# A change to a kernel

A Trainium2 kernel in raw Bass for eight cores. Each change is traced through the code before it is run; then its result is given, and at the end why.

## The inputs

From the reference program:

~~~python
kernel_name = 'mk_recurrent_d1_jaxref_2048_e7dc9e'
def setup_inputs(seed: int = 0):
    np.random.seed(seed)
    _w = jnp.asarray
    def _L0_attn_setup():
        import jax, jax.numpy as jnp
        import numpy as np
        import math
        DIM = 2048
        NUM_HEADS = 32
        HEAD_DIM = DIM // NUM_HEADS
        SEQ_LEN = 2048
        BATCH = 2
        ROPE_BASE = 10000.0
        def apply_rope(inputs, positions):
            head_dim = inputs.shape[-1]
            fraction = 2.0 * jnp.arange(head_dim // 2, dtype=inputs.dtype) / head_dim
            timescale = ROPE_BASE ** fraction
            sinusoid = positions[:, None] / timescale[None, None, :]
            sinusoid = sinusoid[..., None]
            sin = jnp.sin(sinusoid)
            cos = jnp.cos(sinusoid)
            first, second = jnp.split(inputs, 2, axis=-1)
            return jnp.concatenate([first * cos - second * sin, second * cos + first * sin], axis=-1)
        key = jax.random.key(seed)
        ks = jax.random.split(key, 9)
        s = 0.02
        inp = {'x': jax.random.normal(ks[0], (BATCH, SEQ_LEN, DIM), dtype=jnp.float32), 'wq_w': jax.random.normal(ks[1], (DIM, DIM), dtype=jnp.float32) * s, 'wq_b': jnp.zeros((DIM,), dtype=jnp.float32), 'wk_w': jax.random.normal(ks[2], (DIM, DIM), dtype=jnp.float32) * s, 'wk_b': jnp.zeros((DIM,), dtype=jnp.float32), 'wv_w': jax.random.normal(ks[3], (DIM, DIM), dtype=jnp.float32) * s, 'wv_b': jnp.zeros((DIM,), dtype=jnp.float32), 'wo_w': jax.random.normal(ks[4], (DIM, DIM), dtype=jnp.float32) * s, 'wo_b': jnp.zeros((DIM,), dtype=jnp.float32)}
        return inp
    _L0_attn_in = _L0_attn_setup()
    def _L0_ffn_setup():
        import jax, jax.numpy as jnp
        import numpy as np
        EPS = 1e-08
        def _quantize(w):
            gamma = jnp.mean(jnp.abs(w))
            return jnp.clip(jnp.round(w / (gamma + EPS)), -1.0, 1.0)
        def _bitlinear(x, w):
            return jnp.matmul(x, _quantize(w).T)
        key = jax.random.key(seed)
        k1, k2, k3, k4 = jax.random.split(key, 4)
        d, h = (2048, 5632)
        x = jax.random.normal(k1, (4, 2048, d), dtype=jnp.float32)
        w1 = jax.random.normal(k2, (h, d), dtype=jnp.float32)
        w2 = jax.random.normal(k3, (h, d), dtype=jnp.float32)
        w3 = jax.random.normal(k4, (d, h), dtype=jnp.float32)
        return {'x': x, 'w1': w1, 'w2': w2, 'w3': w3}
    _L0_ffn_in = _L0_ffn_setup()
    _d = {
        "L0_attn_x": _L0_attn_in["x"],
        "L0_attn_wq_w": _L0_attn_in["wq_w"],
        "L0_attn_wq_b": _L0_attn_in["wq_b"],
        "L0_attn_wk_w": _L0_attn_in["wk_w"],
        "L0_attn_wk_b": _L0_attn_in["wk_b"],
        "L0_attn_wv_w": _L0_attn_in["wv_w"],
        "L0_attn_wv_b": _L0_attn_in["wv_b"],
        "L0_attn_wo_w": _L0_attn_in["wo_w"],
        "L0_attn_wo_b": _L0_attn_in["wo_b"],
        "L0_ffn_w1": _L0_ffn_in["w1"],
        "L0_ffn_w2": _L0_ffn_in["w2"],
        "L0_ffn_w3": _L0_ffn_in["w3"],
    }
    _x0 = _d["L0_attn_x"]
    _d["L0_attn_x"] = jax.random.normal(jax.random.fold_in(jax.random.key(seed), 1), (8, 2048, 2048), dtype=_x0.dtype)
    del _x0
    return _d
~~~

## The kernel

This version passes the check below. Parts that the changes do not touch are left out, as marked.

~~~python
import contextlib
import math
import numpy as np
import ml_dtypes
import concourse.bass as bass
import concourse.mybir as mybir
from concourse.bass_utils import run_bass_kernel_spmd
F32 = mybir.dt.float32
BF16 = mybir.dt.bfloat16
AF = mybir.ActivationFunctionType
ALU = mybir.AluOpType
AX = mybir.AxisListType
# ... lines 13 to 19 left out
        self.LT = L // 128
        self.DT = self.D // 128
        self.HT = H // 128
        self.OC = self.D // 512
        self.QB = L // 512
def build_nc(cfg: Cfg):
    L, D, H, NH = cfg.L, cfg.D, cfg.H, cfg.NH
    LT, DT, HT, OC, QB = cfg.LT, cfg.DT, cfg.HT, cfg.OC, cfg.QB
    NPR = NH // 2
    NSG = NPR // 2
    VT = LT // 2
# ... lines 31 to 34 left out
    wqk = nc.dram_tensor("wqk", [NPR * 128, DT * 256], F32, kind="ExternalInput")
    wv = nc.dram_tensor("wv", [NSG * 128, DT * 256], F32, kind="ExternalInput")
    wo = nc.dram_tensor("wo", [OC * 128, DT * 512], F32, kind="ExternalInput")
    w1 = nc.dram_tensor("w1", [H, D], F32, kind="ExternalInput")
    w2 = nc.dram_tensor("w2", [H, D], F32, kind="ExternalInput")
    w3 = nc.dram_tensor("w3", [H, D], F32, kind="ExternalInput")
    bqk_c = nc.dram_tensor("bqk", [128, 2 * NPR], F32, kind="ExternalInput")
# ... lines 42 to 48 stand in the diff
    s_sc = nc.dram_tensor("s_sc", [L, D], BF16, kind="Internal")
    hid_sc = nc.dram_tensor("hid_sc", [LT * 128, HT * 128], BF16, kind="Internal")
    def SEM(n):
# ... lines 52 to 62 stand in the diff
    O_TAB = O_ROPE + 12288
    O_EXP = O_TAB + 8192
    O_CS = O_EXP + 6144
    O_R = O_CS + 4096
    O_CTX = O_R + 2048
    O_GAM = O_CTX + 4096
    assert O_GAM + 8192 <= TOP
    nc.sbuf_top = O_XNT
    def SB(n, sh, dt):
# ... lines 72 to 78 stand in the diff
    gacc = SB("gacc", [128, 4 * HT + HT], F32)
    small = SB("small", [128, 96], F32)
    sel, gs, thv, nthv, epsb = small[:, 0:2], small[:, 2:5], small[:, 5:8], small[:, 8:11], small[:, 11:12]
    nm, nx, lnx, selx, mex = small[:, 12:16], small[:, 16:18], small[:, 18:19], small[:, 20:22], small[:, 22:24]
    negm = [small[:, 24:26], small[:, 26:28]]
# ... lines 84 to 92 stand in the diff
    Wqk = [AT(f"Wqk{i}", [128, DT * 256], BF16, O_WQK + 8192 * i) for i in range(2)]
    Wv = [AT(f"Wv{i}", [128, DT * 256], BF16, O_WV + 8192 * i) for i in range(2)]
    qT = [AT(f"qT{i}", [128, L], BF16, O_QK + 8192 * i) for i in range(2)]
    kT = [AT(f"kT{i}", [128, L], BF16, O_QK + 8192 * i + 4096) for i in range(2)]
    qe = [AT(f"qe{i}", [128, 1024], BF16, O_ROPE + 2048 * i) for i in range(2)]
# ... lines 98 to 106 stand in the diff
    pc_at = [O_WQK, O_WQK + 4096, O_V0 + 16384, O_V0 + 20480, O_WQK + 8192, O_WQK + 12288, O_TAB, O_TAB + 4096,
             O_ROPE, O_ROPE + 4096, O_ROPE + 8192, O_GAM, O_GAM + 4096, O_QK, O_QK + 4096]
    piece = [AT(f"piece{i}", [128, L], BF16, pc_at[i]) for i in range(NPR - 1)]
    bob = AT("bob", [128, D], BF16, O_V1)
    stile = [AT(f"stile{i}", [128, 512], BF16, O_V1 + 4096 + 1024 * i) for i in range(4)]
    stg = [AT(f"stg{i}", [128, DT * 128], F32, O_V1 + (8192, 16384, 0)[i]) for i in range(3)]
    wb = [AT(f"wb{i}", [128, DT * 128], BF16, (O_QK + 8192, O_QK + 12288, O_EXP, O_CS)[i]) for i in range(4)]
# ... lines 114 to 128 left out
    with contextlib.ExitStack() as ps_a:
        sc = [ps_a.enter_context(nc.psum_tensor(f"sc{i}", [128, 1024], F32)) for i in range(2)]
        psc = ps_a.enter_context(nc.psum_tensor("psc", [128, 1024], F32))
        R = [ps_a.enter_context(nc.psum_tensor(f"ring{i}", [128, 512], F32)) for i in range(2)]
    with contextlib.ExitStack() as ps_b:
        pstr = [ps_b.enter_context(nc.psum_tensor(f"pstr{i}", [128, 1024], BF16)) for i in range(4)]
# ... lines 135 to 137 left out
    with contextlib.ExitStack() as ps_d:
        po = [ps_d.enter_context(nc.psum_tensor(f"po{i}", [128, 1024], F32)) for i in range(4)]
    d_cst, d_sel, d_bqk = SEM("d_cst"), SEM("d_sel"), SEM("d_bqk")
    d_x = [SEM(f"d_x{i}") for i in range(3)]
    d_tab = SEM("d_tab")
    d_wqk = [SEM("d_wqk0"), SEM("d_wqk1")]
    d_wv, d_bv = [SEM("d_wv0"), SEM("d_wv1")], [SEM("d_bv0"), SEM("d_bv1")]
# ... lines 145 to 150 stand in the diff
    d_st = [SEM(f"d_s_st{i}") for i in range(4)]
    d_stg = [SEM(f"d_stg{i}") for i in range(3)]
    d_g3 = [SEM("d_g3_0"), SEM("d_g3_1")]
    d_w3s = [SEM("d_w3s0"), SEM("d_w3s1")]
    d_w3p = [SEM(f"d_w3p{i}") for i in range(4)]
# ... lines 156 to 162 stand in the diff
    a_qk, v_ro, g_sq = SEM("a_qk_evicted"), SEM("v_rope"), SEM("g_square")
    v_v, v_nr, v_nx, a_ln, v_sel = SEM("v_v"), SEM("v_norm"), SEM("v_normmax"), SEM("a_lognorm"), SEM("v_sel")
    a_m, v_neg = SEM("a_bound"), SEM("v_bound")
    p_sc, a_ex, v_mk, p_av = SEM("p_scores"), SEM("a_exp"), SEM("v_masked"), SEM("p_context")
    v_cs, a_r, v_cx = SEM("v_ctx_copied"), SEM("a_reciprocal"), SEM("v_ctx")
    v_gr, v_gs, p_th, v_th = SEM("v_gamma"), SEM("v_gamma_sum"), SEM("p_threshold"), SEM("v_threshold")
    v_o = SEM("v_oproj")
    p_f1, p_f2 = SEM("p_x1"), SEM("p_x2")
# ... lines 171 to 184 stand in the diff
    user = [-1, -1]
    longs = [0]
    def new_item(kind, a, b):
        if NMM[kind] >= DT:
            bank = longs[0] % 2
            longs[0] += 1
        else:
            bank = longs[0] % 2
        ITEMS.append((kind, a, b))
        BANK.append(bank)
        PREV.append(user[bank])
        user[bank] = len(ITEMS) - 1
        return len(ITEMS) - 1
# ... lines 198 to 210 left out
    for (kind, b) in (("v", 5), ("n", 2), ("v", 6), ("n", 3), ("v", 7), ("m", 0)):
        startup_item(kind, 0, b)
    CHUNK = [[] for _ in range(NT)]
    ENDS = [[] for _ in range(NT + 9)]
    def place(item, m, t):
        if CHUNK[t] and CHUNK[t][-1][0] == item:
            CHUNK[t][-1] = (item, CHUNK[t][-1][1], m + 1)
        else:
            CHUNK[t].append((item, m, m + 1))
        if m + 1 == NMM[ITEMS[item][0]]:
            ENDS[t].append(item)
    def fill(base, seq, inside, steps):
        tot = sum(NMM[i[0]] * COST[i[0]] for i in list(seq) + list(inside.values()))
        k = 0
        for s in seq:
            item = new_item(*s)
            for m in range(NMM[s[0]]):
                place(item, m, base + k * steps // tot)
                k += COST[s[0]]
                if (s, m) in inside:
                    kind = inside[(s, m)][0]
                    short = new_item(*inside[(s, m)])
                    for mm in range(NMM[kind]):
                        place(short, mm, base + k * steps // tot)
                    k += NMM[kind] * COST[kind]
    for p in range(NPR - 1):
        P = p + 1
        g, vt = p // 2 + 1, VT // 2 * (p % 2)
# ... lines 239 to 263 stand in the diff
        IDX[("o", 0, O_IN)] if O_IN < LT else IDX[("o", 1, 0)], NIT))
    FIN = {item: i + 1 for i, item in enumerate(ended)}
    assert len(ended) == NIT and len(FIN) == NIT
    QKH = {}
    ORD = {}
    cnt = {"qk": 0, "v": 0, "n": 0, "m": 0, "g": 0, "o": 0}
    for item in ended:
        kind, a, b = ITEMS[item]
# ... lines 272 to 274 left out
        if kind in "qk":
            QKH[4 * a + 2 * (b // 2) + (kind == "k")] = cnt[c]
    ROPE_AT = [[] for _ in range(NT)]
    SQ_AT = [[] for _ in range(NT)]
# ... lines 279 to 292 stand in the diff
    NU = HT * 4
    NP = HT * 4
    NN = 2 * LT
# ... lines 296 to 302 left out
    def w3_piece(j):
        half, ht, q = j // (2 * HT), (j // 2) % HT, j % 2
# ... lines 305 to 312 left out
    def sp_program(e):
# ... lines 314 to 325 left out
        def gamma_load(j):
            if j >= 2:
                e.wait_ge(v_gr, j - 1)
# ... lines 329 to 337 stand in the diff
            e.dma_start(out=piece[i][:, :], in_=ctx_sc.ap()[i * 128:(i + 1) * 128, :]).then_inc(d_pc, 16)
        def s_store(u):
            oc, lt = u // LT, u % LT
# ... lines 341 to 352 left out
        def w3_load(j):
            ht, c0, _ = w3_piece(j)
            if j >= 2:
                e.wait_ge(v_q3, 2 * (j - 1))
            e.dma_start(out=w3s[j % 2][:, :],
                        in_=w3.ap()[ht * 128:(ht + 1) * 128, c0:c0 + 512]).then_inc(d_w3s[j % 2], 16)
        def hid_load(k):
            lt, half = (k // 2) % LT, k % 2
# ... lines 361 to 365 left out
            e.dma_start(out=hch[k % 3][:, :],
                        in_=hid_sc.ap()[lt * 128:(lt + 1) * 128,
                                        half * HH * 128:(half + 1) * HH * 128]).then_inc(d_hch[k % 3], 16)
        e.dma_start(out=cst[:, :], in_=cst_c.ap()).then_inc(d_cst, 16)
# ... lines 370 to 380 left out
        swap(2)
        swap(3)
# ... lines 383 to 391 stand in the diff
                for h in ROPE_AT[t]:
                    if h % 4 == 3 and h // 4 + 1 < NPR:
                        tab_load(h // 4 + 1)
# ... lines 395 to 432 stand in the diff
        e.wait_ge(p_it, NIT)
        for i in range(4):
            e.wait_ge(d_st[i], 16 * (OC * LT // 4))
# ... lines 436 to 456 left out
    def act_program(e):
        def evict_qk(item):
# ... lines 459 to 464 left out
            e.activation(qe[h % 2][:, (lb % 2) * 512:(lb % 2) * 512 + 512], R[BANK[item]][:, :], AF.Identity,
                         bias=bqk[:, c:c + 1]).then_inc(a_qk, 1)
        def log_norm(p):
# ... lines 468 to 470 left out
            e.activation(lnx[:, :], nx[:, 1:2], AF.Ln).then_inc(a_ln, 1)
        def bound(item):
            p = ITEMS[item][1]
            e.wait_ge(p_it, FIN[item])
            if p >= 1:
# ... lines 476 to 488 stand in the diff
        for (kind, a, b, item) in [("t0", 0, 0, 0)] + STARTUP:
            if kind in ("t", "t0"):
                lt = a + 1 if kind == "t" else 0
                if lt < LT:
# ... lines 493 to 495 left out
                    e.activation(std[lt % 2][:, :], mv[lt % 2][:, 1:2], AF.Sqrt, bias=epsb[:, :]).then_inc(a_sd, 1)
                if kind == "t":
                    for half in range(2):
                        e.wait_ge(p_tr, 2 * a + half + 1)
                        e.copy(bass.AP(XNT, (a // 4) * DT * 512 + half * 8 * 512 + (a % 4) * 128,
                                       [[DT * L, 128], [512, 8], [1, 128]]),
                               bass.AP(pstr[(a % 2) * 2 + half], 0,
                                       [[1024, 128], [128, 8], [1, 128]])).then_inc(a_xnt, 1)
            elif kind in "qk":
                evict_qk(item)
                if kind == "k" and b == 3:
                    e.preload_act_table_set("natural_log_exp_and_others")
# ... lines 508 to 535 stand in the diff
            e.dma_start(out=bass.AP(hid_sc, lb * 4 * 128 * HT * 128 + ht * 128,
# ... lines 537 to 543 stand in the diff
                e.wait_ge(v_hd, u - 1)
            e.activation(sgb[u % 2][:, :], px1[u % 4][:, :], AF.Sigmoid).then_inc(a_sg, 1)
# ... lines 546 to 571 left out
    def pe_program(e):
        def bank_free(item):
            if PREV[item] >= 0:
                kind = ITEMS[PREV[item]][0]
                sem = {"q": a_qk, "k": a_qk, "v": v_v, "n": v_nr, "m": a_m, "g": v_th, "o": v_o}[kind]
                e.wait_ge(sem, ORD[PREV[item]])
        def run_item(item, m0, m1):
            kind, a, b = ITEMS[item]
            ps = R[BANK[item]]
            if m0 == 0:
# ... lines 582 to 598 left out
                elif kind == "o":
                    if b == 0:
                        e.wait_ge(d_wo[a % 2], 64 * (a // 2 + 1))
                    if a == 0 and b == 0:
                        e.wait_ge(d_pc, 16 * (NPR - 1))
            for m in range(m0, m1):
                first, last = m == 0, m == NMM[kind] - 1
                if kind in "qk":
                    c = m * 256 + (128 if kind == "k" else 0)
                    ins = e.matmul(ps[:, :], Wqk[a % 2][:, c:c + 128],
                                   XNT[:, (b * DT + m) * 512:(b * DT + m) * 512 + 512], start=first, stop=last)
                elif kind == "v":
                    lt, dt = 2 * b + m // DT, m % DT
                    c = ((lt // 4) * DT + dt) * 512 + (lt % 4) * 128
                    ins = e.matmul(ps[:, (m // DT) * 256:(m // DT) * 256 + 256], XNT[:, c:c + 128],
                                   Wv[a % 2][:, dt * 256:(dt + 1) * 256], start=(dt == 0), stop=(dt == DT - 1))
                elif kind == "n":
                    ins = e.matmul(ps[m * 64:m * 64 + 64, :], bones, sq[m][:, (b % 2) * 512:(b % 2) * 512 + 512],
                                   start=True, stop=True)
                elif kind == "m":
                    ins = e.matmul(ps[:, 0:2], ones_f[:, :], selx[:, :], start=True, stop=True)
                elif kind == "g":
                    ins = e.matmul(ps[:, 0:2], ones_f[:, :], gs[:, 0:2], start=True, stop=True)
                else:
# ... lines 623 to 629 stand in the diff
                ins.then_inc(p_it, 1)
        e.wait_ge(d_cst, 16)
        e.wait_ge(v_ms, 3)
        for (kind, a, b, item) in STARTUP:
            if kind == "t":
# ... lines 635 to 637 left out
                for half in range(2):
                    for j in range(8):
                        dt = half * 8 + j
                        ins = e.transpose(pstr[(a % 2) * 2 + half][:, j * 128:(j + 1) * 128],
                                          xc[a % 2][:, dt * 128:(dt + 1) * 128], ident)
                    ins.then_inc(p_tr, 1)
# ... lines 644 to 684 stand in the diff
        for u in range(O_IN, OC * LT):
            run_item(IDX[("o", u // LT, u % LT)], 0, DT)
# ... lines 687 to 693 stand in the diff
                e.wait_ge(v_gs, 3)
                e.wait_ge(v_hd, u - 3)
                e.matmul(px2[u % 4][:, 0:1], ones_f[:, :], gs[:, 2:3], start=True, stop=True).then_inc(p_th, 1)
            for k, (pp, sem) in enumerate(((px1, p_f1), (px2, p_f2))):
# ... lines 698 to 704 left out
                for dt in range(DT):
                    ins = e.matmul(pp[u % 4][:, :], wb[i % 4][:, dt * 128:(dt + 1) * 128],
                                   XNT[:, (lb * DT + dt) * 512:(lb * DT + dt) * 512 + 512],
                                   start=(dt == 0), stop=(dt == DT - 1))
                ins.then_inc(sem, 1)
        for n in range(NN):
# ... lines 711 to 718 left out
            if n < NN - 1:
                for half in range(2):
                    k = 2 * n + half
                    e.wait_ge(d_hch[k % 3], 16 * (k // 3 + 1))
                    for h in range(HH):
                        ht = half * HH + h
                        for c in range(2):
                            ins = e.matmul(po[n % 4][:, c * 512:(c + 1) * 512],
# ... lines 727 to 729 left out
                    ins.then_inc(p_hc, 1)
            else:
                e.wait_ge(d_hch[(2 * n) % 3], 16 * (2 * n // 3 + 1))
                e.wait_ge(d_hch[(2 * n + 1) % 3], 16 * ((2 * n + 1) // 3 + 1))
                for c in range(2):
                    for ht in range(HT):
                        k = 2 * n + ht // HH
                        ins = e.matmul(po[n % 4][:, c * 512:(c + 1) * 512],
# ... lines 738 to 740 left out
                    ins.then_inc(p_hc, 1)
    def dve_program(e):
# ... lines 743 to 752 left out
        def centre(lt):
            b = lt % 2
            e.wait_ge(a_sd, lt + 1)
            e.reciprocal(rstd[b][:, :], std[b][:, :]).then_inc(v_rs, 1)
# ... lines 757 to 759 left out
            e.tensor_scalar(xc[b][:, :], xs[lt % 3][:, :], mv[b][:, 0:1], rstd[b][:, 0:1],
                            ALU.subtract, ALU.mult).then_inc(v_xc, 1)
        def evict_v(item):
            g, j = ITEMS[item][1], ITEMS[item][2]
            e.wait_ge(p_it, FIN[item])
# ... lines 765 to 774 stand in the diff
            if p >= 1:
                e.wait_ge(v_nx, 2 * p)
            e.tensor_reduce(nm[:, lb:lb + 1], R[BANK[item]][:, :], AX.X, ALU.max).then_inc(v_nr, 1)
# ... lines 778 to 791 left out
        def bound(p):
            e.wait_ge(a_m, p + 1)
            if p >= 2:
                e.wait_ge(a_ex, 2 * SPP * (p - 1))
            e.tensor_scalar_mul(negm[p % 2][:, :], mex[:, :], -0.125 * (1 + 2.0 ** -6)).then_inc(v_neg, 1)
        def rope(h):
            p, s = h // 4, h % 2
            c0 = ((h % 4) // 2) * 1024
# ... lines 800 to 802 left out
            if h % 4 == 0:
                e.wait_ge(d_tab, 16 * (p + 1))
                if p >= 2:
                    e.wait_ge(p_sc, 2 * SPP * (p - 1))
                elif p == 1:
                    e.wait_ge(v_xc, LT)
            e.wait_ge(g_sq, h + 1)
            e.tensor_tensor(qe[s][:, :], qe[s][:, :], tab[:, c0:c0 + 1024], ALU.mult).then_inc(v_ro, 1)
            e.tensor_tensor(qs[s][:, :], qs[s][:, :], tab[:, L + c0:L + c0 + 1024], ALU.mult).then_inc(v_ro, 1)
            e.wait_ge(v_ro, 3 * h + 2)
# ... lines 813 to 830 stand in the diff
                            ALU.add).then_inc(v_o, 1)
        def w12_quant(i):
# ... lines 833 to 839 left out
            e.scalar_tensor_tensor(wb[i % 4][:, :], stg[i % 3][:, :], thv[:, k:k + 1], wb[i % 4][:, :],
                                   ALU.is_gt, ALU.add).then_inc(v_q, 1)
        def w3_quant(j):
# ... lines 843 to 852 left out
            e.scalar_tensor_tensor(dst, w3s[s][:, :], thv[:, 2:3], dst,
                                   ALU.is_gt, ALU.add).then_inc(v_q3, 1)
        e.memset(ones_f[:, :], 1.0).then_inc(v_ms, 1)
        e.memset(epsb[:, :], 1e-5).then_inc(v_ms, 1)
        e.memset(rsc[:, :], 52 * math.log(2.0)).then_inc(v_ms, 1)
# ... lines 858 to 873 left out
        norm(IDX[("n", 0, 3)])
        select(0)
# ... lines 876 to 885 stand in the diff
                    evict_v(item)
                elif kind == "n":
# ... lines 888 to 890 left out
                elif kind == "g":
                    e.wait_ge(p_it, FIN[item])
                    e.tensor_scalar(thv[:, 0:2], R[BANK[item]][:, 0:2], 0.5 / (H * D), 0.5e-8,
# ... lines 894 to 909 stand in the diff
                if t >= 2 and SEL_AT[t - 2] >= 0:
                    bound(SEL_AT[t - 2])
                for h in ROPE_AT[t]:
# ... lines 913 to 917 left out
            if t == GSTEPS:
                for m in range(2):
                    e.wait_ge(v_gr, NG)
                    e.tensor_reduce(gs[:, m:m + 1], gacc[:, m * NG1:(m + 1) * NG1], AX.X, ALU.add).then_inc(v_gs, 1)
        e.wait_ge(v_th, 2)
        for u in range(O_IN, OC * LT):
            o_evict(IDX[("o", u // LT, u % LT)])
            if u == 24:
                e.wait_ge(p_sc, 2 * NT)
# ... lines 927 to 930 left out
        for u in range(NU):
# ... lines 932 to 936 left out
            e.tensor_tensor(hidb[lb][:, :], sgb[u % 2][:, :], px2[u % 4][:, :], ALU.mult).then_inc(v_hd, 1)
# ... lines 938 to 940 left out
            elif ht < HH:
# ... lines 942 to 945 left out
                if j == HT - 1:
                    e.wait_ge(v_g3, HT)
                    e.tensor_reduce(gs[:, 2:3], gacc[:, NG:NG + HT], AX.X, ALU.add).then_inc(v_gs, 1)
            if u == U3 - 4:
                e.wait_ge(p_th, 1)
                e.tensor_scalar(thv[:, 2:3], px2[(u + 1) % 4][:, 0:1], 0.5 / (H * D), 0.5e-8,
                                ALU.mult, ALU.add).then_inc(v_th, 1)
# ... lines 953 to 960 left out
        for n in range(NN):
# ... lines 962 to 964 left out
            for c in range(1 if n < NN - 1 else 2):
# ... lines 966 to 968 left out
                e.tensor_tensor(po[n % 4][:, cc], po[n % 4][:, cc], sob[:, cc], ALU.mult).then_inc(v_sg, 1)
                e.wait_ge(d_xob, 16 * (n + 1))
                e.wait_ge(v_sg, n + c + 1)
                e.tensor_tensor(xob[:, cc], po[n % 4][:, cc], xob[:, cc], ALU.add).then_inc(v_ou, 1)
    def pool_program(e):
        def wqk_load(p, j):
            if p >= 2 and j == 0:
                e.wait_ge(p_it, FIN[IDX[("k", p - 2, 3)]])
            e.dma_start(out=Wqk[p % 2][:, j * 1024:(j + 1) * 1024],
                        in_=wqk.ap()[p * 128:(p + 1) * 128, j * 1024:(j + 1) * 1024]).then_inc(d_wqk[p % 2], 16)
        def wv_load(g, j):
            if g >= 2 and j == 0:
                e.wait_ge(p_it, FIN[IDX[("v", g - 2, VT - 1)]])
                e.wait_ge(v_v, VT * (g - 1))
            e.dma_start(out=Wv[g % 2][:, j * 1024:(j + 1) * 1024],
                        in_=wv.ap()[g * 128:(g + 1) * 128, j * 1024:(j + 1) * 1024]).then_inc(d_wv[g % 2], 16)
            if j == 3:
                if g == 1:
                    e.wait_ge(p_tr, 2 * LT)
                e.dma_start(out=bvb[g % 2][:, :],
                            in_=bass.AP(bv_c, g * 256, [[0, 128], [0, 2], [1, 256]])).then_inc(d_bv[g % 2], 16)
        def square(h):
# ... lines 991 to 994 left out
            e.tensor_tensor(sq[s][:, :], qe[s][:, :], qe[s][:, :], ALU.mult).then_inc(g_sq, 1)
        def wo_load(oc, j):
            e.dma_start(out=wos[oc % 2][:, j * 2048:(j + 1) * 2048],
                        in_=wo.ap()[oc * 128:(oc + 1) * 128, j * 2048:(j + 1) * 2048]).then_inc(d_wo[oc % 2], 16)
# ... lines 999 to 1006 stand in the diff
        square(0)
        square(1)
        for j in range(4):
            wqk_load(1, j)
        square(2)
# ... lines 1012 to 1033 stand in the diff
            for j in range(4):
                wo_load(oc, j)
        e.wait_ge(v_hd, NU)
        for b in range(4):
            e.wait_ge(d_hst[b], 16 * HT)
        for j in range(2 * HT, NP):
            ht, c0, _ = w3_piece(j)
            s, _, prev = w3p_slot(j)
            e.wait_ge(v_q3, 2 * (prev + 1))
            e.dma_start(out=w3s[s][:, :],
                        in_=w3.ap()[ht * 128:(ht + 1) * 128, c0:c0 + 512]).then_inc(d_w3p[s], 16)
# ... lines 1045 to 1062 left out
def make_consts(cfg: Cfg):
    L, NH = cfg.L, cfg.NH
# ... lines 1065 to 1067 left out
    cos = np.cos(ang).astype(np.float32).astype(ml_dtypes.bfloat16).T
    sin = np.sin(ang).astype(np.float32).astype(ml_dtypes.bfloat16).T
    head = np.arange(NH * 64) // 64
    sign = np.where(np.arange(NH * 64) % 64 < 32, -1.0, 1.0).astype(ml_dtypes.bfloat16)
    tab = np.concatenate([cos[head], sin[head] * sign[:, None]], axis=1)
# ... lines 1073 to 1079 stand in the diff
    w = np.asarray(w, np.float32)
    w = w.reshape(w.shape[0] // n, n, cfg.DT, 128)
    return w.transpose(0, 3, 2, 1)
def make_in_maps(cfg, x_all, wq_, bq_, wk_, bk_, wv_, bv_, wo_, bo_, w1_, w2_, w3_, n_cores):
    tab, cst, sel = make_consts(cfg)
# ... lines 1085 to 1117 left out
~~~

## The check

Each version is built for the chip and then run in the instruction-level simulator with its race detector on. The run must end, and the outputs must be finite and agree with the reference within bounds. A version can fail by a data race, a semaphore race, a deadlock, NaN or inf, wrong values, a read of memory that it has not written, or a refusal by the build. The simulator fills memory that was never written with NaN and refuses most reads of bytes that still belong to an earlier tile.

## Change 1, to the kernel above

~~~diff
--- before.py
+++ after.py
@@ -42,7 +42,7 @@
     bv_c = nc.dram_tensor("bv", [1, D], F32, kind="ExternalInput")
     bo_c = nc.dram_tensor("bo", [1, D], F32, kind="ExternalInput")
     tab_c = nc.dram_tensor("tab_c", [NPR * 128, 2 * L], BF16, kind="ExternalInput")
-    cst_c = nc.dram_tensor("cst_c", [128, 320], BF16, kind="ExternalInput")
+    cst_c = nc.dram_tensor("cst_c", [128, 352], BF16, kind="ExternalInput")
     sel_c = nc.dram_tensor("sel_c", [128, 2], F32, kind="ExternalInput")
     out_t = nc.dram_tensor("out", [L, D], F32, kind="ExternalOutput")
     ctx_sc = nc.dram_tensor("ctx_sc", [D, L], BF16, kind="Internal")
@@ -52,11 +52,11 @@
         return es.enter_context(nc.semaphore(n))
     TOP = nc.sbuf_top
     X_SZ = DT * L * 2
-    V_SZ = 2 * LT * 192 * 2
-    O_XNT = (TOP - (X_SZ + 4 * V_SZ + 94208)) // 64 * 64
+    V_SZ = 2 * LT * 128 * 2
+    O_XNT = (TOP - (X_SZ + 143360)) // 64 * 64
     O_V0 = O_XNT + X_SZ
-    O_V1 = O_V0 + 2 * V_SZ
-    O_WQK = O_V1 + 2 * V_SZ
+    O_V1 = O_V0 + 24576
+    O_WQK = O_V1 + 24576
     O_WV = O_WQK + 16384
     O_QK = O_WV + 16384
     O_ROPE = O_QK + 16384
@@ -72,7 +72,7 @@
         return es.enter_context(nc.sbuf_tensor(n, sh, dt))
     def AT(n, sh, dt, off):
         return nc.alloc_sbuf_tensor_at(n, sh, dt, offset=off)
-    cst = SB("cst", [128, 320], BF16)
+    cst = SB("cst", [128, 352], BF16)
     ones_f = SB("ones_f", [128, 128], F32)
     bqk = SB("bqk_sb", [128, 2 * NPR], F32)
     bvb = [SB("bvb0", [128, 512], BF16), AT("bvb1", [128, 512], BF16, O_V0 + 20480)]
@@ -84,9 +84,9 @@
     mv, std = [small[:, 28:30], small[:, 30:32]], [small[:, 32:33], small[:, 33:34]]
     rstd, rsc = [small[:, 34:35], small[:, 35:36]], small[:, 36:37]
     st6 = [small[:, 48:72], small[:, 72:96]]
-    tri, ident, bones = cst[:, 0:128], cst[:, 128:256], cst[:, 256:320]
+    tri, ident, bones, ones_b = cst[:, 0:128], cst[:, 128:256], cst[:, 256:320], cst[:, 320:352]
     XNT = AT("XNT", [128, DT * L], BF16, O_XNT)
-    V = [AT("V0", [128, 2 * LT * 192], BF16, O_V1), AT("V1", [128, 2 * LT * 192], BF16, O_V1 + V_SZ)]
+    V = [AT("V0", [128, 2 * LT * 128], BF16, O_V1), AT("V1", [128, 2 * LT * 128], BF16, O_V1 + V_SZ)]
     xs = [AT("xs0", [128, D], F32, O_V0), AT("xs1", [128, D], F32, O_V0 + 8192),
           AT("xs2", [128, D], F32, O_QK + 8192)]
     xc = [AT("xc0", [128, D], BF16, O_V0 + 16384), AT("xc1", [128, D], BF16, O_V0 + 20480)]
@@ -98,9 +98,10 @@
     qs = [AT(f"qs{i}", [128, 1024], BF16, O_ROPE + 4096 + 2048 * i) for i in range(2)]
     sq = [AT(f"sq{i}", [128, 1024], BF16, O_ROPE + 8192 + 2048 * i) for i in range(2)]
     tab = AT("tab", [128, 2 * L], BF16, O_TAB)
-    expb = [AT(f"expb{i}", [128, 1024], BF16, O_EXP + 2048 * i) for i in range(3)]
-    cs = AT("cs", [128, 1024], F32, O_CS)
-    rr = AT("rr", [128, 512], F32, O_R)
+    expb = [AT("expb0", [128, 2048], BF16, O_EXP), AT("expb1", [128, 2048], BF16, O_V1 + 16384)]
+    cs = [AT(f"cs{i}", [128, 512], F32, O_CS + 2048 * i) for i in range(2)]
+    rs = [AT(f"rs{i}", [128, 256], F32, O_EXP + 4096 + 1024 * i) for i in range(2)]
+    rr = [AT("rr0", [128, 512], F32, O_R), AT("rr1", [128, 512], F32, O_V1 + 20480)]
     ctxo = [AT(f"ctxo{i}", [128, 512], BF16, O_CTX + 1024 * i) for i in range(QB)]
     gch = [AT(f"gch{i}", [128, 1024], F32, O_GAM + 4096 * i) for i in range(2)]
     wos = [AT("wo0", [128, DT * 512], BF16, O_WV), AT("wo1", [128, DT * 512], BF16, O_V0)]
@@ -145,6 +146,7 @@
     d_sw = [SEM("d_swap0"), SEM("d_swap1")]
     d_g = [SEM("d_gamma0"), SEM("d_gamma1")]
     d_ctx = [SEM(f"d_ctx_st{i}") for i in range(QB)]
+    d_rr = [SEM("d_recip0"), SEM("d_recip1")]
     d_wo = [SEM("d_wo0"), SEM("d_wo1")]
     d_bo = SEM("d_bo")
     d_pc = SEM("d_pieces")
@@ -156,7 +158,7 @@
     d_hst = [SEM(f"d_hid_st{i}") for i in range(4)]
     d_hch = [SEM(f"d_hch{i}") for i in range(3)]
     d_xob, d_sob, d_out = SEM("d_xob"), SEM("d_sob"), SEM("d_out")
-    v_ms, g_ms = SEM("v_memsets"), SEM("g_memsets")
+    v_ms = SEM("v_memsets")
     v_st, a_sd, v_rs, v_xc = SEM("v_stats"), SEM("a_std"), SEM("v_rstd"), SEM("v_centred")
     p_tr, a_xnt = SEM("p_transposed"), SEM("a_xnt")
     p_it = SEM("p_item")
@@ -171,14 +173,20 @@
     v_q, v_g3, v_q3 = SEM("v_w12_ternary"), SEM("v_w3_gamma"), SEM("v_w3_ternary")
     a_sg, v_hd = SEM("a_sigmoid"), SEM("v_hidden")
     p_hc, a_g, v_sg, v_ou = SEM("p_down"), SEM("a_silu"), SEM("v_gated"), SEM("v_out")
-    STEPS = [(p, qb, kt) for p in range(NPR) for qb in range(QB) for kt in range(4 * qb + 4)]
+    STEPS = [(p, qb, kp) for p in range(NPR) for qb in range(QB) for kp in range(2 * qb + 2)]
     NT = len(STEPS)
     SPP = NT // NPR
     NB = NPR * QB
     MK = [0]
-    for (p, qb, kt) in STEPS:
-        MK.append(MK[-1] + (1 if kt >= 4 * qb else 0))
-    BLK_END = {t: p * QB + qb for t, (p, qb, kt) in enumerate(STEPS) if kt == 4 * qb + 3}
+    for (p, qb, kp) in STEPS:
+        MK.append(MK[-1] + (1 if kp >= 2 * qb else 0))
+    BLK_END = {t: p * QB + qb for t, (p, qb, kp) in enumerate(STEPS) if kp == 2 * qb + 1}
+    LAST = {b: t for t, b in BLK_END.items()}
+    def keys(t):
+        qb, kp = STEPS[t][1], STEPS[t][2]
+        offs = [max(0, 2 * kp + j - 4 * qb) * 128 for j in range(2)]
+        second = 256 if kp == 2 * qb + 1 else 512
+        return [(2 * kp, offs[0], 0), (2 * kp + 1, offs[1], second)], second + 512 - offs[1]
     NMM = {"q": DT, "k": DT, "v": 2 * DT, "o": DT, "n": 2, "m": 1, "g": 1}
     COST = {"q": 2, "k": 2, "v": 1, "n": 2, "m": 2}
     ITEMS, BANK, PREV = [], [], []
@@ -239,25 +247,25 @@
         qk = [("q", P, 0), ("q", P, 1), ("k", P, 0), ("k", P, 1), ("q", P, 2), ("q", P, 3), ("k", P, 2), ("k", P, 3)]
         inside = {(("k", P, 2), 4): ("n", P, 0), (("k", P, 2), 10): ("n", P, 1)}
         if g < NSG:
-            inside[(("v", g, vt + 2), 6)] = ("n", P, 2)
-            inside[(("v", g, vt + 2), 18)] = ("n", P, 3)
+            inside[(("v", g, vt + 1), 6)] = ("n", P, 2)
+            inside[(("v", g, vt + 1), 18)] = ("n", P, 3)
             inside[(("v", g, vt + 3), 4)] = ("m", P, 0)
-            fill(p * SPP, qk + [("v", g, vt + j) for j in range(4)], inside, SPP)
+            fill(p * SPP, qk + [("v", g, vt + j) for j in range(VT // 2)], inside, SPP)
         else:
-            fill(p * SPP, qk, inside, 27)
-            for b, t in ((2, 32), (3, 33)):
+            fill(p * SPP, qk, inside, 13)
+            for b, t in ((2, 15), (3, 16)):
                 short = new_item("n", P, b)
                 place(short, 0, p * SPP + t)
                 place(short, 1, p * SPP + t)
-            place(new_item("m", P, 0), 0, p * SPP + 37)
+            place(new_item("m", P, 0), 0, p * SPP + 18)
     base = (NPR - 1) * SPP
-    place(new_item("g", 0, 0), 0, base + 6)
-    O_IN = 10
+    place(new_item("g", 0, 0), 0, base + 3)
+    O_IN = 7
     for u in range(OC * LT):
         item = new_item("o", u // LT, u % LT)
         if u < O_IN:
             for m in range(DT):
-                place(item, m, base + 8 + (u * DT + m) // 5)
+                place(item, m, base + 8 + (u * DT + m) // 10)
     NIT = len(ITEMS)
     IDX = {s: i for i, s in enumerate(ITEMS)}
     ended = [s[3] for s in STARTUP if s[0] != "t"] + [i for ends in ENDS for i in ends] + list(range(
@@ -279,14 +287,14 @@
     for p in range(1, NPR):
         for h, s in enumerate((("q", p, 1), ("k", p, 1), ("q", p, 3), ("k", p, 3))):
             t = next(t for t in range(NT) if IDX[s] in ENDS[t])
-            ROPE_AT[t + 6].append(4 * p + h)
-            SQ_AT[t + 2].append(4 * p + h)
+            ROPE_AT[t + 3].append(4 * p + h)
+            SQ_AT[t + 1].append(4 * p + h)
     SEL_AT = [-1] * NT
     for p in range(1, NPR):
-        SEL_AT[(p - 1) * SPP + 37] = p
+        SEL_AT[(p - 1) * SPP + 17] = p
     NG1 = 2 * HT
     NG = 2 * NG1
-    GSTEPS = (NPR - 2) * SPP + 20
+    GSTEPS = (NPR - 2) * SPP + 10
     def g_upto(t):
         return min(t, GSTEPS) * NG // GSTEPS
     NW = 2 * HT
@@ -329,9 +337,19 @@
             e.dma_start(out=gch[j % 2][:, :], in_=gamma_src(j)).then_inc(d_g[j % 2], 16)
         def ctx_store(b):
             p, qb = b // QB, b % QB
-            e.wait_ge(v_cx, 2 * (b + 1))
+            e.wait_ge(v_cx, b + 1)
             e.dma_start(out=ctx_sc.ap()[p * 128:(p + 1) * 128, qb * 512:(qb + 1) * 512],
                         in_=ctxo[qb][:, :]).then_inc(d_ctx[qb], 16)
+        def spread(b):
+            e.wait_ge(a_r, 2 * (b + 1))
+            if b >= 2:
+                e.wait_ge(v_cx, b - 1)
+            for h in range(2):
+                for half in range(2):
+                    g = 2 * h + half
+                    for i in range(2):
+                        e.dma_start(out=rr[b % 2][h * 64 + i * 32:h * 64 + i * 32 + 32, half * 256:half * 256 + 256],
+                                    in_=rs[b % 2][g * 32:g * 32 + 32, :]).then_inc(d_rr[b % 2], 16)
         def piece_load(i):
             for qb in range(QB):
                 e.wait_ge(d_ctx[qb], 16 * (i + 1))
@@ -383,9 +401,11 @@
         tab_load(1)
         gamma_load(0)
         gamma_load(1)
-        for t in range(NT + 6):
+        for t in range(NT + 7):
+            if t - 3 in BLK_END:
+                spread(BLK_END[t - 3])
             if t < NT:
-                for item in ENDS[t - 2] if t >= 2 else []:
+                for item in ENDS[t - 1] if t >= 1 else []:
                     kind, a, b = ITEMS[item]
                     if kind in "qk" and b % 2 == 1:
                         swap(4 * a + 2 * (b // 2) + (kind == "k"))
@@ -395,38 +415,38 @@
                 for j in range(g_upto(t) + 2, g_upto(t + 1) + 2):
                     if j < NG:
                         gamma_load(j)
-                if t == (NPR - 2) * SPP + 2:
-                    e.wait_ge(p_av, 2 * SPP * 12)
+                if t == (NPR - 2) * SPP + 1:
                     e.wait_ge(p_it, FIN[IDX[("k", NPR - 2, 3)]])
                     e.wait_ge(v_v, VT * NSG)
                     for i in range(4):
                         piece_load(i)
-                if t == (NPR - 2) * SPP + 24:
+                if t == (NPR - 2) * SPP + 12:
                     e.wait_ge(v_gr, NG)
                     piece_load(11)
                     piece_load(12)
-                if t == (NPR - 2) * SPP + 31:
+                if t == (NPR - 2) * SPP + 16:
                     e.wait_ge(p_it, FIN[IDX[("k", NPR - 1, 3)]])
                     piece_load(4)
                     piece_load(5)
-                if t == (NPR - 2) * SPP + 36:
+                if t == (NPR - 2) * SPP + 18:
                     e.wait_ge(v_ro, 12 * NPR)
                     e.wait_ge(p_it, FIN[IDX[("n", NPR - 1, 3)]])
                     for i in range(6, 11):
                         piece_load(i)
-                if t == (NPR - 1) * SPP + 2:
+                if t == (NPR - 1) * SPP + 1:
                     e.wait_ge(p_sc, 2 * SPP * (NPR - 1))
                     piece_load(13)
-                if t == (NPR - 1) * SPP + 5:
+                if t == (NPR - 1) * SPP + 6:
                     piece_load(14)
             for item in ENDS[t - 1] if t >= 1 else []:
                 kind, a, b = ITEMS[item]
                 if kind == "o":
                     s_store(a * LT + b)
-            if t - 5 in BLK_END and STEPS[t - 5][0] < NPR - 1:
-                ctx_store(BLK_END[t - 5])
-        e.wait_ge(p_av, 2 * NT)
+            if t - 6 in BLK_END and STEPS[t - 6][0] < NPR - 1:
+                ctx_store(BLK_END[t - 6])
+        e.wait_ge(p_av, NT)
         w12_load(0)
+        e.wait_ge(v_cx, NB)
         w12_load(1)
         for u in range(O_IN, OC * LT):
             s_store(u)
@@ -476,13 +496,14 @@
                 e.wait_ge(v_neg, p)
             e.activation(mex[:, :], R[BANK[item]][:, 0:2], AF.Exp).then_inc(a_m, 1)
         def reciprocal(b):
-            e.wait_ge(v_cs, 2 * (b + 1))
-            if b >= 1:
-                e.wait_ge(v_cx, 2 * b)
-            e.activation(rr[0:64, :], cs[64:128, 0:512], AF.Ln, scale=2.0 ** 52).then_inc(a_r, 1)
-            e.activation(rr[64:128, :], cs[0:64, 512:1024], AF.Ln, scale=2.0 ** 52).then_inc(a_r, 1)
-            e.wait_ge(a_r, 3 * b + 2)
-            e.activation(rr[:, :], rr[:, :], AF.Exp, bias=rsc[:, :], scale=-1.0).then_inc(a_r, 1)
+            t = LAST[b]
+            e.wait_ge(p_av, t + 1)
+            if b >= 2:
+                e.wait_ge(d_rr[b % 2], 128 * (b // 2))
+            s = 512 + 256 * (b % 2)
+            e.activation(rs[b % 2][:, :], psc[:, s:s + 256], AF.Ln, scale=2.0 ** 52).then_inc(a_r, 1)
+            e.wait_ge(a_r, 2 * b + 1)
+            e.activation(rs[b % 2][:, :], rs[b % 2][:, :], AF.Exp, bias=rsc[:, :], scale=-1.0).then_inc(a_r, 1)
         e.preload_act_table_set("sqrt_and_others")
         e.wait_ge(v_ms, 3)
         e.wait_ge(d_bqk, 16)
@@ -508,28 +529,27 @@
             elif kind == "m":
                 log_norm(0)
                 bound(item)
-        for t in range(NT + 5):
+        for t in range(NT + 3):
             if t < NT:
                 p = STEPS[t][0]
-                off = max(0, STEPS[t][2] - 4 * STEPS[t][1]) * 128
+                w = keys(t)[1]
                 if t % SPP == 0:
                     e.wait_ge(v_neg, p + 1)
                 for h in range(2):
                     e.wait_ge(p_sc, 2 * t + h + 1)
-                    if t >= 3:
-                        e.wait_ge(p_av, 2 * (t - 3) + h + 1)
-                    e.activation(expb[t % 3][:, h * 512:h * 512 + 512 - off],
-                                 sc[t % 2][:, h * 512:h * 512 + 512 - off], AF.Exp,
+                    if t >= 2:
+                        e.wait_ge(p_av, t - 1)
+                    e.activation(expb[t % 2][:, h * 1024:h * 1024 + w], sc[h][:, 0:w], AF.Exp,
                                  bias=negm[p % 2][:, h:h + 1], scale=0.125).then_inc(a_ex, 1)
-            for item in ENDS[t - 2] if t >= 2 else []:
+            for item in ENDS[t - 1] if t >= 1 else []:
                 if ITEMS[item][0] in "qk":
                     evict_qk(item)
                 elif ITEMS[item][0] == "m":
                     bound(item)
             if t < NT and SEL_AT[t] >= 0:
                 log_norm(SEL_AT[t])
-            if t - 4 in BLK_END:
-                reciprocal(BLK_END[t - 4])
+            if t - 2 in BLK_END:
+                reciprocal(BLK_END[t - 2])
         def hid_store(u):
             ht, lb = u // 4, u % 4
             e.wait_ge(v_hd, u + 1)
@@ -537,7 +557,7 @@
                                     [[HT * 128, 128], [128 * HT * 128, 4], [1, 128]]),
                         in_=hidb[lb][:, :].rearrange("p (a c) -> p a c", a=4)).then_inc(d_hst[lb], 16)
         e.preload_act_table_set("sigmoid_and_others")
-        e.wait_ge(v_cx, 2 * NB)
+        e.wait_ge(v_cx, NB)
         for u in range(NU):
             e.wait_ge(p_f1, u + 1)
             if u >= 2:
@@ -623,7 +643,7 @@
                     if m < NPR - 1:
                         c = piece[m][:, b * 128:(b + 1) * 128]
                     else:
-                        e.wait_ge(v_cx, 2 * ((NPR - 1) * QB + b // 4 + 1))
+                        e.wait_ge(v_cx, (NPR - 1) * QB + b // 4 + 1)
                         c = ctxo[b // 4][:, (b % 4) * 128:(b % 4) * 128 + 128]
                     ins = e.matmul(ps[:, :], c, wos[a % 2][:, m * 512:(m + 1) * 512], start=first, stop=last)
             if m1 == NMM[kind]:
@@ -644,41 +664,54 @@
             else:
                 run_item(item, 0, NMM[kind])
         def scores(t):
-            p, qb, kt = STEPS[t]
-            off = max(0, kt - 4 * qb) * 128
+            p, qb, kp = STEPS[t]
             if t % SPP == 0:
                 e.wait_ge(v_ro, 12 * (p + 1))
                 if p == 0:
                     e.wait_ge(a_xnt, 2 * LT)
-            if t >= 2:
-                e.wait_ge(a_ex, 2 * (t - 1))
-            for h in range(2):
-                e.matmul(sc[t % 2][:, h * 512:h * 512 + 512 - off],
-                         kT[p % 2][h * 64:h * 64 + 64, kt * 128:kt * 128 + 128],
-                         qT[p % 2][h * 64:h * 64 + 64, qb * 512 + off:qb * 512 + 512],
-                         start=True, stop=True).then_inc(p_sc, 1)
+            if t >= 1:
+                e.wait_ge(a_ex, 2 * t)
+            for j, (kt, off, at) in enumerate(keys(t)[0]):
+                for h in range(2):
+                    ins = e.matmul(sc[h][:, at:at + 512 - off],
+                                   kT[p % 2][h * 64:h * 64 + 64, kt * 128:kt * 128 + 128],
+                                   qT[p % 2][h * 64:h * 64 + 64, qb * 512 + off:qb * 512 + 512],
+                                   start=True, stop=True)
+                    if j == 1:
+                        ins.then_inc(p_sc, 1)
         def context(t):
-            p, qb, kt = STEPS[t]
-            off = max(0, kt - 4 * qb) * 128
+            p, qb, kp = STEPS[t]
+            b = p * QB + qb
             g, pl = p // 2, p % 2
             if t % (2 * SPP) == 0:
                 e.wait_ge(v_v, VT * (g + 1))
-                e.wait_ge(g_ms, 2)
             e.wait_ge(a_ex, 2 * (t + 1))
-            if kt >= 4 * qb:
+            if kp >= 2 * qb:
                 e.wait_ge(v_mk, MK[t + 1])
-            for h in range(2):
-                if kt == 0 and p + qb > 0:
-                    e.wait_ge(v_cs, 2 * (p * QB + qb) - 1 + h)
-                c = (kt * 2 + pl) * 192 + h * 64
-                e.matmul(psc[:, h * 512 + off:h * 512 + 512], V[g % 2][:, c:c + 128],
-                         expb[t % 3][:, h * 512:h * 512 + 512 - off],
-                         start=(kt == 0), stop=(kt == 4 * qb + 3)).then_inc(p_av, 1)
+            if kp == 0 and b >= 1:
+                e.wait_ge(v_cs, b)
+            if kp == 0 and b >= 2:
+                e.wait_ge(a_r, 2 * (b - 2) + 1)
+            for (kt, off, at) in keys(t)[0]:
+                for h in range(2):
+                    c = (kt * 2 + pl) * 128 + h * 64
+                    e.matmul(psc[h * 64:h * 64 + 64, off:512], V[g % 2][:, c:c + 64],
+                             expb[t % 2][:, h * 1024 + at:h * 1024 + at + 512 - off],
+                             start=(kt == 0), stop=(kt == 4 * qb + 3))
+            for (kt, off, at) in keys(t)[0]:
+                for h in range(2):
+                    for half in range(2):
+                        c0, c1 = max(off, half * 256), half * 256 + 256
+                        if c0 < c1:
+                            r, s = (2 * h + half) * 32, 512 + 256 * (b % 2) - half * 256
+                            ins = e.matmul(psc[r:r + 32, s + c0:s + c1], ones_b,
+                                           expb[t % 2][:, h * 1024 + at + c0 - off:h * 1024 + at + c1 - off],
+                                           start=(kt == 0), stop=(kt == 4 * qb + 1 + 2 * half))
+            ins.then_inc(p_av, 1)
         scores(0)
-        scores(1)
         for t in range(NT):
-            if t + 2 < NT:
-                scores(t + 2)
+            if t + 1 < NT:
+                scores(t + 1)
             for (item, m0, m1) in CHUNK[t]:
                 run_item(item, m0, m1)
             context(t)
@@ -687,7 +720,8 @@
         for u in range(NU):
             ht, lb = u // 4, u % 4
             if u == 0:
-                e.wait_ge(v_cs, 2 * NB)
+                e.wait_ge(v_cs, NB)
+                e.wait_ge(a_r, 2 * NB)
             if u == 2:
                 e.wait_ge(v_o, OC * LT)
             if u == U3 - 3:
@@ -765,10 +799,9 @@
             if j == 0:
                 e.wait_ge(d_bv[g % 2], 16 * (g // 2 + 1))
                 if g >= 2:
-                    e.wait_ge(p_av, 2 * 2 * SPP * (g - 1))
-            e.tensor_tensor(bass.AP(V[g % 2], j * 4 * 192, [[2 * LT * 192, 128], [192, 4], [128, 2], [1, 64]]),
-                            bass.AP(R[BANK[item]], 0, [[512, 128], [128, 4], [64, 2], [1, 64]]),
-                            bass.AP(bvb[g % 2], 0, [[512, 128], [128, 4], [64, 2], [1, 64]]), ALU.add).then_inc(v_v, 1)
+                    e.wait_ge(p_av, 2 * SPP * (g - 1))
+            e.tensor_tensor(V[g % 2][:, j * 512:(j + 1) * 512], R[BANK[item]][:, :], bvb[g % 2][:, :],
+                            ALU.add).then_inc(v_v, 1)
         def norm(item):
             p, lb = ITEMS[item][1], ITEMS[item][2]
             e.wait_ge(p_it, FIN[item])
@@ -813,18 +846,17 @@
             e.tensor_tensor(dst[:, c0:c0 + 1024], qe[s][:, :], qs[s][:, :], ALU.add).then_inc(v_ro, 1)
         def scale(b):
             qb = b % QB
-            e.wait_ge(a_r, 3 * (b + 1))
+            e.wait_ge(d_rr[b % 2], 128 * (b // 2 + 1))
             if b >= QB:
                 e.wait_ge(d_ctx[qb], 16 * (b // QB))
-            e.tensor_tensor(ctxo[qb][0:64, :], cs[0:64, 0:512], rr[0:64, :], ALU.mult).then_inc(v_cx, 1)
-            e.tensor_tensor(ctxo[qb][64:128, :], cs[64:128, 512:1024], rr[64:128, :], ALU.mult).then_inc(v_cx, 1)
+            e.tensor_tensor(ctxo[qb][:, :], cs[b % 2][:, :], rr[b % 2][:, :], ALU.mult).then_inc(v_cx, 1)
         def o_evict(item):
             oc, lt = ITEMS[item][1], ITEMS[item][2]
             u = oc * LT + lt
             e.wait_ge(p_it, FIN[item])
             if u == 0:
                 e.wait_ge(d_bo, 16)
-                e.wait_ge(p_av, 2 * SPP * (NPR - 2))
+                e.wait_ge(p_av, SPP * (NPR - 2))
             if u >= 4:
                 e.wait_ge(d_st[u % 4], 16 * (u // 4))
             e.tensor_tensor(stile[u % 4][:, :], R[BANK[item]][:, :], bob[:, oc * 512:(oc + 1) * 512],
@@ -876,10 +908,10 @@
         evict_v(IDX[("v", 0, 7)])
         bound(0)
         for t in range(NT + 6):
-            if t < NT and STEPS[t][2] >= 4 * STEPS[t][1]:
+            if t < NT and STEPS[t][2] >= 2 * STEPS[t][1]:
                 e.wait_ge(a_ex, 2 * (t + 1))
-                ex = bass.AP(expb[t % 3], 0, [[1024, 128], [512, 2], [1, 128]])
-                e.tensor_tensor(ex, ex, bass.AP(cst, 0, [[320, 128], [0, 2], [1, 128]]), ALU.mult).then_inc(v_mk, 1)
+                ex = bass.AP(expb[t % 2], 0, [[2048, 128], [1024, 2], [keys(t)[0][1][2], 2], [1, 128]])
+                e.tensor_tensor(ex, ex, bass.AP(cst, 0, [[352, 128], [0, 2], [0, 2], [1, 128]]), ALU.mult).then_inc(v_mk, 1)
             for item in ENDS[t - 1] if t >= 1 else []:
                 kind = ITEMS[item][0]
                 if kind == "v":
@@ -894,16 +926,14 @@
                                     ALU.mult, ALU.add).then_inc(v_th, 1)
                     e.wait_ge(v_th, 1)
                     e.tensor_scalar_mul(nthv[:, 0:2], thv[:, 0:2], -1.0).then_inc(v_th, 1)
+            if t - 1 in BLK_END:
+                b = BLK_END[t - 1]
+                e.wait_ge(p_av, t)
+                if b >= 2:
+                    e.wait_ge(v_cx, b - 1)
+                e.tensor_copy(cs[b % 2][:, :], psc[:, 0:512]).then_inc(v_cs, 1)
             if t - 5 in BLK_END:
                 scale(BLK_END[t - 5])
-            if t - 1 in BLK_END:
-                b = BLK_END[t - 1]
-                if b >= 1:
-                    e.wait_ge(v_cx, 2 * b)
-                    e.wait_ge(a_r, 3 * b)
-                for h in range(2):
-                    e.wait_ge(p_av, 2 * (t - 1) + h + 1)
-                    e.tensor_copy(cs[:, h * 512:(h + 1) * 512], psc[:, h * 512:(h + 1) * 512]).then_inc(v_cs, 1)
             if t < NT:
                 if SEL_AT[t] >= 0:
                     select(SEL_AT[t])
@@ -999,8 +1029,6 @@
         e.wait_ge(d_x[0], 16)
         for j in range(4):
             wqk_load(0, j)
-        for i in range(2):
-            e.memset(bass.AP(V[i], 64, [[2 * LT * 192, 128], [192, 2 * LT], [1, 64]]), 1.0).then_inc(g_ms, 1)
         e.wait_ge(d_x[2], 16)
         for j in range(4):
             wv_load(0, j)
@@ -1012,22 +1040,22 @@
         square(3)
         for t in range(NT):
             p, i = t // SPP, t % SPP
-            if i in (1, 4, 7, 10) and (p == 0 or p % 2 == 1) and (p + 3) // 2 < NSG:
-                wv_load((p + 3) // 2, i // 3)
-            if i in (12, 14, 16, 18) and p == 0:
-                wqk_load(2, i // 2 - 6)
+            if i in (1, 2, 4, 5) and (p == 0 or p % 2 == 1) and (p + 3) // 2 < NSG:
+                wv_load((p + 3) // 2, i * 2 // 3)
+            if i in (6, 7, 8, 9) and p == 0:
+                wqk_load(2, i - 6)
             for h in SQ_AT[t]:
                 square(h)
-            if i in (28, 31, 34, 37) and p + 3 < NPR:
-                wqk_load(p + 3, (i - 28) // 3)
-            if p == 13 and i in (2, 6, 10, 14):
-                wo_load(1, i // 4)
+            if i in (14, 15, 17, 18) and p + 3 < NPR:
+                wqk_load(p + 3, (i - 13) * 2 // 3)
+            if p == 13 and i in (1, 3, 5, 7):
+                wo_load(1, i // 2)
             if t == 14 * SPP + 1:
                 e.wait_ge(p_it, FIN[IDX[("v", NSG - 1, VT - 1)]])
-            if p == 14 and i in (2, 7, 12, 17):
-                wo_load(0, i // 5)
-            if t == 14 * SPP + 4:
-                e.wait_ge(p_av, 2 * 14 * SPP)
+            if p == 14 and i in (1, 3, 6, 8):
+                wo_load(0, i * 2 // 5)
+            if t == 14 * SPP + 2:
+                e.wait_ge(p_av, 14 * SPP)
                 e.dma_start(out=bob[:, :], in_=bass.AP(bo_c, 0, [[0, 128], [1, D]])).then_inc(d_bo, 16)
         for oc in range(2, OC):
             e.wait_ge(p_it, FIN[IDX[("o", oc - 2, LT - 1)]])
@@ -1073,7 +1101,7 @@
     i = np.arange(128)
     tri = i[None, :] >= i[:, None]
     bones = np.arange(64)[None, :] // 32 == i[:, None] // 64
-    cst = np.concatenate([tri, np.eye(128, dtype=bool), bones], axis=1).astype(ml_dtypes.bfloat16)
+    cst = np.concatenate([tri, np.eye(128, dtype=bool), bones, np.ones((128, 32), dtype=bool)], axis=1).astype(ml_dtypes.bfloat16)
     sel = np.stack([(i // 32) % 2 == h for h in range(2)], axis=1).astype(np.float32) * (0.5 / 32)
     return np.ascontiguousarray(tab).astype(ml_dtypes.bfloat16), np.ascontiguousarray(cst), sel
 def column_blocks(cfg, w, n):
~~~

### Trace

1. Hunks in order.
 - `cst_c` and `cst` grow from 320 to 352 columns.
 - `V_SZ` falls to 8192; V0 is at O_V1, V1 at O_V1+8192.
 - `ones_b` is cst columns 320:352.
 - `expb` becomes two 4096 B tiles (O_EXP, O_V1+16384). `cs` becomes two 2048 B tiles. `rs` is new (O_EXP+4096, +5120). `rr` is two tiles (O_R, O_V1+20480).
 - `d_rr` is added and `g_ms` removed.
 - STEPS holds key pairs, so SPP is 20 and NT 320. MK, BLK_END, LAST and `keys` follow.
 - Item placement, ROPE_AT, SQ_AT, SEL_AT and GSTEPS are rescaled.
 - SP: `spread`, ctx_store, swap and piece thresholds.
 - ACT: `reciprocal` reads psc directly; exp is per head, up to 1024 wide.
 - PE: `scores` and `context` are rewritten, with sums in psc 512:1024.
 - DVE: evict_v, scale, mask and cs copy.
 - Pool: load positions, ones memset gone.
 - Host: ones are appended to cst.

2. Space. X_SZ is 65536. The tail is 24576+24576+94208 = 143360, the same as the old 49152+94208. Growth below O_XNT is 64 B. The named tiles there take 704+512+128+1024+880+384 = 3632 B. If TOP is 208 KiB, O_XNT is 212992-208896 = 4096, which holds them. In the V1 area, expb1 takes 16384..20480 and rr1 20480..22528, inside 24576. rs ends at O_EXP+6144 = O_CS.

3. `keys` by hand. For qb=0, kp=0: offs 0,128, second 512, w=896. For kp=1: offs 256,384, second 256, w=256+128=384. A full step gives w=1024. At kp=1 both score matmuls share one bank of `sc[h]` with start=True. The second clears bits, not data, and each group is single, so values stand. No unwritten column is read by exp.

4. Mask. `[[2048,128],[1024,2],[second,2],[1,128]]` covers the first 128 columns of each key block, which is the diagonal in both kinds of step. MK rises once per masked step, and `context` waits `v_mk, MK[t+1]`. Closed.

5. Is the context arithmetic right? V column `(kt*2+pl)*128+h*64` matches the plain eviction at `j*512` (kt=2j gives j*512). Heads go to partitions 0:64 and 64:128, disjoint quadrants, so each start clears only its own. Sums: r=(2h+half)*32 gives 0,32,64,96, legal column tiles. For half=1, s+c0 = 512+256*(b%2)+(c0-256). At kt=2 of qb=0, half 0 has c0=256=c1 and is skipped, and its stop came at kt=1. The last `ins` is kt=4qb+3, h=1, half=1, which always exists, so p_av rises once a step.

6. Reciprocal route. `rs` partition group g=2h+half is copied by 8 DMAs to rr rows h*64+i*32, columns half*256; 8*16 = 128 matches `128*(b//2+1)`. Reuse of rs: Ln for b waits d_rr at 128*(b//2), which is block b-2 complete. Reuse of rr: `spread` waits v_cx b-1, so scale(b-2) is done. cs reuse waits the same value. All three close.

7. Can the queues block one another? BLK_END steps are 1,5,11,19,21,25. DVE copies block 5 at trip 26, after scale(3) at trip 24. PE context(22) wants a_r of block 3, given at ACT trip 21 after exp(21), whose scores PE issued at trip 20. SP spreads at e+3, ACT reciprocates at e+2, DVE scales at e+5, and ctx_store follows at e+6. No cycle appears.

8. Rescaled placement. The fill total is 256+128+16+2=402, so the last k item ends near 262*20/402 = 13, its square is at 14 and its rope at 16, before scores(20) at PE trip 19. n items finish at 15, select is at 17, and m falls at 373*20/402 = 18. ACT and DVE `bound` run at trip 19, before exp(20). piece_load(14) comes at base+6, after the ctx_store at base+5. Item o0 starts at base+8. Pool indices such as `(i-13)*2//3` give 0,1,2,3 for 14,15,17,18.

9. Overlays at the end. `w12_load(0)` over V1 waits p_av NT. stg1 covers expb1 and rr1, and waits v_cx NB before its load. bob over V0 waits 14*SPP. PE reuses the banks after `v_cs, NB` and `a_r, 2*NB`. Waits inside w12_quant are left out and cannot be checked.

10. PSUM banks. psc 0:512 is one bank. DVE reads it with `e.tensor_copy(cs[b % 2][:, :], psc[:, 0:512])`, and the next block's context waits `v_cs, b`. That bank closes.

11. The sums bank is 512:1024, a single 2 KiB bank for both parities of b. ACT reads `psc[:, s:s + 256]` for block b on all 128 partitions. What holds PE off that bank meanwhile? Context of block b+1 waits v_cs b+1 (a DVE copy) and, from block 2 on, `a_r, 2 * (b - 2) + 1` in its own numbering: the Ln two blocks back. Nothing waits for the Ln of the block just before.

12. Run it for block 0, LAST=1. ACT trip 3: exp(3), then Ln of block 0 over columns 512:768 after p_av 2. PE: context(2) and context(3) belong to block 1 and write columns 768:1024 in all four quadrants. context(2) needs a_ex 6 and v_cs 1; context(3) needs a_ex 8, the very exp(3) that precedes the Ln on ACT. PE can therefore write this bank while ACT reads it. Block 1 has no a_r wait at all. The same shape recurs later: block 4 waits a_r 5 (Ln of block 2), while Ln of block 3 may still run.

13. Does disjointness of columns save it? The bytes differ, so values are unharmed in an address-only view. The Trainium skill's PSUM page says a TensorE write and a ScalarE read in one bank and quadrant at once collide even at disjoint columns, and that guarding must be by bank × quadrant.

14. Weighing. Layout, counts, masks and sums trace correctly, so wrong values or deadlock look unlikely. The one unordered pair is ACT's Ln read of psc 512:1024 against PE's ones matmuls of the next block, recurring at block boundaries. The forecast is a PSUM bank conflict, with a pass left open if the detector compares only bytes.

Verdict before the run: it fails with a data race (chance of passing: 36 in 100).

### Result

The version failed with a data race.

~~~text
PsumBankConflict: PSUM bank conflict (core 0): Activation READ(psc) and the earlier PE WRITE(psc) both use PSUM bank 5, partitions 0-31, and nothing orders them: the earlier instruction is PE instruction #721 and engine Activation is only synchronized with PE instructions through #706.
Prior Instruction I-7374 :  PE Matmult out=[dt.float32@psc_set+768:[[1024, 32], [1, 256]]] in=[dt.bfloat16@expb0_67_set:[[2048, 128], [1, 256]], dt.bfloat16@cst_set+320:[[352, 128], [1, 32]]] start_tensor_calc=True stop_tensor_calc=False tile_size=(128, 32) tile_position=(0, 0) 
Current Instruction I-2778 : ACT Activation out=[dt.float32@rs0_71_set:[[256, 128], [1, 256]]] in=[dt.float32@psc_set+512:[[1024, 128], [1, 256]], 0, 4503599627370496, 0] func=ActivationFunctionType.Ln  update:S[a_reciprocal]++1
~~~

## Trying a fix

Steps 11 and 12 found it. Activation's READ of psc bank 5 is the Ln over columns 512:768. PE's #721 writes 768:1024, the next block's ones matmul, and Activation is ordered only through #706. `context` must wait for the Ln of block b - 1, value 2 * (b - 1) + 1, from block 1 on.

~~~diff
--- before.py
+++ after.py
@@ -691,6 +691,6 @@
             if kp == 0 and b >= 1:
                 e.wait_ge(v_cs, b)
-            if kp == 0 and b >= 2:
-                e.wait_ge(a_r, 2 * (b - 2) + 1)
+            if kp == 0 and b >= 1:
+                e.wait_ge(a_r, 2 * (b - 1) + 1)
             for (kt, off, at) in keys(t)[0]:
                 for h in range(2):
~~~

Every ones matmul of a new block now follows the previous block's Ln, for both parities. The new risk is a cycle. With e = LAST[b - 1], that Ln follows exp(e+2), whose scores PE issues before context(e+1), and exp(e+2) needs only context(e). Evictions on that trip use items PE ran already. No space or count changes. Left-out waits, and a later fault hidden by this early stop, keep some doubt. Chance of passing: 80 in 100.

The patched version failed with a data race.

~~~text
RaceCondition: Single-core race (core 0)
READ(cs1_70) without proper synchronization with prior op WRITE(cs1_70) which is DVE instruction #941, but this READ is only synchronized with DVE instructions through #940.
Prior Instruction I-29624 : DVE TensorCopy out=[dt.float32@cs1_70_set:[[512, 128], [1, 512]]] in=[dt.float32@psc_set:[[1024, 128], [1, 512]]]  update:S[v_ctx_copied]++1
Current Instruction I-29627 : DVE TensorTensor out=[dt.bfloat16@ctxo3_78_set:[[512, 128], [1, 512]]] in=[dt.float32@cs1_70_set:[[512, 128], [1, 512]], dt.float32@rr1_74_set:[[512, 128], [1, 512]]] op=AluOpType.mult  update:S[v_ctx]++1
~~~

### A second try, on top of the first

The bank conflict is gone. A second fault of the change, which the first stop hid, now shows. The prior op is the `tensor_copy` into cs1, DVE #941, counted on `v_cs`. The current op is the multiply in `scale` into ctxo3, ordered only through #940. The old `scale` waited for `a_r`, and the old `reciprocal` had waited for `v_cs`, so the copy was covered. The new `reciprocal` waits for `p_av` and reads psc, and `scale` waits for `d_rr`, a chain that never passes through the copy. For earlier blocks a later `context` waits for `v_cs`, which can order the copy indirectly. The last block, 63, has none, and it fits cs1 and ctxo3. `scale(b)` must wait for `v_cs` at b + 1. Placed there, one wait covers every block.

~~~diff
--- before.py
+++ after.py
@@ -848,4 +848,5 @@
             qb = b % QB
             e.wait_ge(d_rr[b % 2], 128 * (b // 2 + 1))
+            e.wait_ge(v_cs, b + 1)
             if b >= QB:
                 e.wait_ge(d_ctx[qb], 16 * (b // QB))
~~~

Block b's copy is the increment of `v_cs` to b + 1, issued at trip LAST[b] + 1, four trips before `scale(b)` on the same queue, so the wait cannot hang. Reuse of cs is already held by `v_cx` at b - 1, and rr by `d_rr`. No space or count changes. The stop probably came near the end of attention, so the later phases, whose overlays rest partly on left-out waits, remain the main doubt. Chance of passing: 82 in 100.

The patched version passed the check.

The pass confirms both waits together; the patched version was not run on a chip. Both cure real faults, and the kernel keeps key pairs, separate sums and PSUM reads. The `a_r` wait in `context` also holds the value matmuls of columns 0:512, giving up their overlap with the Ln. It could stand before the sums loop. "rr by `d_rr`" is false for reuse: `spread` holds that with `e.wait_ge(v_cx, b - 1)`; `d_rr` covers the read.

## Why change 1 failed

The deciding rule, in the message and the Trainium skill's PSUM page, is ordering by bank × quadrant, disjoint columns included. Before the change ACT read `cs`, and PE waited for `v_cs`, so DVE's copies were the only readers of `psc` to hold PE for. The skill measures error 1004 and wrong data when such accesses overlap on a chip, so results on a chip can be harmed; this kernel was not run on one.

The second rule is that, off TensorE, queue order alone does not make a read on the same engine safe after its producer. The read must be ordered after the producer's completion, for example by a wait on its semaphore, by a chain of waits that passes through it or by an explicit drain. A neighbouring chain does not supply that order once it bypasses the producer and all later work of the producer's engine.

The trace in hindsight. The forecast named the first failure rightly, and steps 11 and 12 decided it. The result settles the doubt left in step 14: the detector compares banks and partitions, not bytes alone. Step 14's "The one unordered pair" is false, since the cs copy and `scale` were a second one. Step 6 followed the reuse of rs, rr and cs but not the first read of cs after its copy. One detail in step 5 is false as a general statement: the last `ins` is at kt=4qb+3 only in the step that closes a block, and in the other steps it is at kt=2*kp+1 with h=1, half=1. That matmul always exists too, so the count of one p_av per step stands. The recount agrees on 208896 B, 3632 B, the fill total of 402, the block ends 1, 5, 11, 19, 21, 25 and a_r 5 for block 4. Step 2 rested on an assumed TOP. Step 9 left w12_quant open, whose lines are left out.

To carry over. When a change lets a second engine read PSUM directly and splits one bank between alternating blocks, check that the next block's matmuls wait for every reader of that bank, since disjoint columns give no protection. Then check that each reader of the old copy is still ordered after it, directly or through a chain of waits.
